# A change to a kernel

A Trainium2 kernel in raw Bass. Each change is traced through the code before it is run; then its result is given, and at the end why.

## The inputs

From the reference program:

~~~python
kernel_name = 'mk_rec_standalone_d1_rec_r8_39ba68'
~~~

The reference program's inputs, by name, type and shape:

~~~text
r_user_emb: float32 [2048, 16]
r_seq1_emb: float32 [2048, 200, 16]
r_target1_emb: float32 [2048, 16]
r_seq2_emb: float32 [2048, 200, 16]
r_target2_emb: float32 [2048, 16]
r_seq1_len: int32 [2048]
r_seq2_len: int32 [2048]
L0_rec_aW1: float32 [64, 16]
L0_rec_ab1: float32 [16]
L0_rec_aal1: float32 [16]
L0_rec_aW2: float32 [16, 8]
L0_rec_ab2: float32 [8]
L0_rec_aal2: float32 [8]
L0_rec_aW3: float32 [8, 1]
L0_rec_ab3: float32 [1]
L0_rec_mW1: float32 [80, 32]
L0_rec_mb1: float32 [32]
L0_rec_mal1: float32 [32]
L0_rec_mW2: float32 [32, 16]
L0_rec_mb2: float32 [16]
L0_rec_mal2: float32 [16]
L0_rec_mW3: float32 [16, 1]
L0_rec_mb3: float32 [1]
~~~

## The kernel

This version passes the check below. Parts that the changes do not touch are left out, as marked.

~~~python
from contextlib import ExitStack
import numpy as np
import concourse.bass as bass
from concourse import mybir
F32 = mybir.dt.float32
BF16 = mybir.dt.bfloat16
I32 = mybir.dt.int32
U16 = mybir.dt.uint16
ALU = mybir.AluOpType
ACT = mybir.ActivationFunctionType
AX_X = mybir.AxisListType.X
P = 128
B, L, D = 2048, 200, 16
AH1, AH2 = 16, 8
MH1, MH2 = 32, 16
TU = 64
NT = 2 * B // TU
NG, NU = 8, 8
COLS = NU * L
HC = COLS // 2
W2C = 2 * L
AJ = AH1 + AH2
PARTS = 3
NI, NA = 4, 2
NK = L // (NA * NI)
NC = 4
KC = -(-NK // NC)
K_OF = [0, KC, 2 * KC, NK - KC]
QJ = 8
TS = NA * KC * QJ
TW, TC, TM = 4, 8, 2
RX = 6
T_HEAD = [0, NT // 2 - 4, NT // 2]
HCOLS = [NU * t for t in T_HEAD]
C_G8 = 0
C_G16 = C_G8 + 8
C_G32 = C_G16 + 4
C_SEL = C_G32 + 4
C_M8 = C_SEL + 3
C_E16 = C_M8 + 64
C_ONE = C_E16 + P
C_IOTA = C_ONE + 256
C_END = C_IOTA + L
# ... lines 44 to 50 left out
K_END = K_B3 + 2
# ... lines 52 to 57 left out
    big = np.zeros((P, C_END), np.float32)
# ... lines 59 to 67 left out
    hot = np.zeros((P, 2, L), np.float32)
# ... lines 69 to 74 left out
def build(nc, tokens_t, tokens_r, targets, lens, heads, params, cbig, chot, y_out):
    bias1_dram = nc.dram_tensor("bias1_parts", (2, 2, PARTS, NT, 4 * 64), BF16).ap()
    bias2_dram = nc.dram_tensor("bias2_parts", (2, 2, PARTS, 2 * NT, 64), BF16).ap()
    mask_dram = nc.dram_tensor("mask_rows", (2, NG, NT, HC), BF16).ap()
    with ExitStack() as ctx:
        def sb(name, shape, dt=F32):
            return ctx.enter_context(nc.sbuf_tensor(name, shape, dt))
        def psum(name, shape):
            return ctx.enter_context(nc.psum_tensor(name, shape, F32))
        def sem(name):
            return ctx.enter_context(nc.semaphore(name))
        big = sb("big", [P, C_END])
        hot = sb("hot", [P, W2C], BF16)
        w16 = sb("w16", [P, N16])
        w2r = sb("w2r", [P, AH2 + 4])
# ... lines 90 to 97 left out
        tT = sb("tT", [P, NT * NU])
        UT = sb("UT", [P, 2, NT // 4, NU])
        Dall = sb("Dall", [P, 3, AJ])
# ... lines 101 to 104 left out
        BDc = sb("BDc", [P, NG * AJ])
# ... lines 106 to 110 left out
        beta1 = sb("beta1", [P, 1])
        W2b = sb("W2b", [P, AH2])
        BD2 = sb("BD2", [P, 32])
# ... lines 114 to 132 left out
        Mc = sb("Mc", [P, 2, 4, 2, 2 * L], BF16)
        pooled = sb("pooled", [P, NT * NU])
        X = sb("X", [P, RX, COLS])
        cb1 = sb("cb1", [P, 2, TC, 256], BF16)
        cb2 = sb("cb2", [P, 2, TC, P], BF16)
        Wt = sb("Wt", [P, 2, AJ * NU])
        Wc = sb("Wc", [P, 2, TW, AJ * NU])
        W = sb("W", [P, 2, TW, 3, 4, AH2 * NU])
        M2 = sb("M2", [P, 2, TM, HC], BF16)
        G1 = sb("G1", [P, 2, 2, HC])
        G2 = sb("G2", [P, 2, HC])
        H2 = sb("H2", [P, 2, HC])
        Hm = sb("Hm", [P, 2, HC])
# ... lines 146 to 152 left out
        x1 = psum("x1", [P, 2, 512])
        x2 = psum("x2", [P, 2, 512])
        sc = psum("sc", [P, 4, 512])
        big_in, hot_in, w16_in, k8_in, w32_in, mw1_in, b1_in, mb_in, lens_in, targets_in, users_in = (
            sem(n) for n in ("big_in", "hot_in", "w16_in", "k8_in", "w32_in", "mw1_in", "b1_in", "mb_in", "lens_in",
                             "targets_in", "users_in"))
        x_in = [sem(f"x_in{k}") for k in range(RX)]
        cb_in = [sem(f"cb_in{k}") for k in range(2)]
        w_in = [sem(f"w_in{k}") for k in range(2)]
        m_in = [sem(f"m_in{k}") for k in range(2)]
        bias_stored, mask_stored, y_stored = sem("bias_stored"), sem("mask_stored"), sem("y_stored")
        dve_chain, pool_chain = sem("dve_chain"), sem("pool_chain")
        dall_ready, t_done, ts_ready, small_done, dj_ready, bdc_ready, c_done = (
            sem(n) for n in ("dall_ready", "t_done", "ts_ready", "small_done", "dj_ready", "bdc_ready", "c_done"))
        w2_in = sem("w2_in")
        first_w = sem("first_w")
        wt_ready, head_scaled, lin2_done, mb_ready = (
            sem(n) for n in ("wt_ready", "head_scaled", "lin2_done", "mb_ready"))
        c2_evac, c3a_ready, c3b_ready, zeroed, bd2_ready, w3_ready, mask_ready, m_ready = (
            sem(n) for n in ("c2_evac", "c3a_ready", "c3b_ready", "zeroed", "bd2_ready", "w3_ready", "mask_ready",
                             "m_ready"))
        wc_ready, l1_done, silu1_done, x2_done, silu2_done, h2_done, hm_done, sc_done, ttr_done = (
            sem(n) for n in ("wc_ready", "l1_done", "silu1_done", "x2_done", "silu2_done", "h2_done", "hm_done",
                             "sc_done", "ttr_done"))
        hid1_done, hid2_done, hid3_done, hsilu1, hsilu2, hgate1, hgate2, ytanh, y_ready = (
            sem(n) for n in ("hid1_done", "hid2_done", "hid3_done", "hsilu1", "hsilu2", "hgate1", "hgate2", "ytanh",
                             "y_ready"))
        def loads_of_weights(group):
            return (group + 1) // 2 if group % 2 else group // 2
        hid1 = x1[:, :, 0:256]
        hid2 = x2[:, 0, 0:256]
        hid3 = x2[0:NG, 1, 0:256]
        block = ctx.enter_context(nc.Block())
        @block.sync
        def _(sp):
            def load_x(t):
                sp.dma_start(X[:, t % RX, :], tokens_t[t]).then_inc(x_in[t % RX], 16)
            def load_biases(group):
                k, ts = group % 2, slice(group * TC, group * TC + TC)
                for r in range(2):
                    sp.dma_start(cb1[64 * r:64 * r + 2 * PARTS, k], bias1_dram[:, r, :, ts]).then_inc(cb_in[k], 16)
                for b in range(2):
                    sp.dma_start(cb2[64 * b:64 * b + 2 * PARTS, k],
                                 bias2_dram[b, :, :, 2 * group * TC:2 * group * TC + 2 * TC]).then_inc(cb_in[k], 16)
            def spread_weights(group):
                k = group % 2
                sp.wait_ge(wc_ready, TW * group + TW)
                for g in range(NG):
                    sp.dma_start(W[16 * g:16 * g + 16, k, :, :, g % 4].rearrange("p t m n -> p (t m) n"),
                                 Wc[16 * g:16 * g + 16, k].rearrange("p t (m n) -> p (t m) n", m=3)
                                 ).then_inc(w_in[k], 16)
            def load_masks(group):
                k, t = group % 2, group * TM
                sp.dma_start(M2[:, k], mask_dram[:, :, t:t + TM].rearrange("c n t m -> (c n) (t m)").unsqueeze(1)
                             .to_broadcast([16, AH2, TM * HC])).then_inc(m_in[k], 16)
            def load_users(n):
                q, j = n // 2, n % 2
                for tp in range(2):
                    at = 64 * j + 16 * tp
                    sp.dma_start(UT[32 * q + 16 * j:32 * q + 16 * j + 16, tp],
                                 heads[at:at + 16, 0:512].rearrange("p (t c) -> p t c", c=32)[:, :, 8 * q:8 * q + 8]
                                 ).then_inc(users_in, 16)
# ... lines 215 to 228 left out
            sp.dma_start(w16[:],
                         params[0:16, 0:N16].unsqueeze(0).to_broadcast([8, 16, N16])).then_inc(w16_in, 16)
            sp.dma_start(tT[:], targets).then_inc(targets_in, 16)
            load_x(0)
            load_x(1)
            sp.wait_ge(c3a_ready, PARTS)
            for c in range(2):
                sp.dma_start(bias1_dram[c].rearrange("r n t m -> t (r n) m"),
                             C3a[c:P:2].rearrange("p r n m -> p (r n) m")).then_inc(bias_stored, 16)
            sp.wait_ge(c3b_ready, PARTS)
            sp.dma_start(bias2_dram.rearrange("b r n t m -> t (b r n) m"),
                         C3b[:].rearrange("p b r n m -> p (b r n) m")).then_inc(bias_stored, 16)
            sp.wait_ge(zeroed, 3)
            sp.wait_ge(bias_stored, 48)
            load_biases(0)
            load_x(2)
            sp.wait_ge(mask_ready, 4)
            for c in range(2):
                sp.dma_start(mask_dram[c].rearrange("n t m -> t n m")[0:TC],
                             Mc[c:2 * TC:2].rearrange("p a g b m -> p (a g) (b m)")).then_inc(mask_stored, 16)
            sp.wait_ge(mask_stored, 32)
            load_masks(0)
            for c in range(2):
                sp.dma_start(mask_dram[c].rearrange("n t m -> t n m")[TC:],
                             Mc[2 * TC + c:P:2].rearrange("p a g b m -> p (a g) (b m)")).then_inc(mask_stored, 16)
            load_masks(1)
            load_biases(1)
            for s in range(NT):
                if s % TC == 0 and s >= TC and s + TC < NT:
                    sp.wait_ge(x2_done, s)
                    load_biases(s // TC + 1)
                if s % TW == 0 and s + TW < NT:
                    if s >= TW:
                        sp.wait_ge(x2_done, s)
                    spread_weights(s // TW + 1)
                if s % TM == 0 and s >= 2 * TM and s < NT:
                    sp.wait_ge(sc_done, s - TM)
                    if s == TC:
                        sp.wait_ge(mask_stored, 64)
                    load_masks(s // TM)
                if s + 3 < NT:
                    if s + 3 >= RX:
                        sp.wait_ge(ttr_done, s + 4 - RX)
# ... lines 272 to 276 left out
            for n in range(2):
                lo, hi = T_HEAD[n] // 2, T_HEAD[n + 1] // 2
                sp.wait_ge(y_ready, n + 1)
                for z in range(2):
                    for j in range(2):
                        row = 2 * j + z
                        sp.dma_start(y_out[row:row + 1, 32 * lo:32 * hi].rearrange("o (t q u) -> (o q) t u", q=4, u=NU),
                                     yo[j:NG:2, z, lo:hi, :]).then_inc(y_stored, 16)
            sp.wait_ge(y_stored, 2 * 16 * 4)
        @block.scalar
        def _(act):
            act.dma_start(big[:], cbig).then_inc(big_in, 16)
            act.dma_start(b1r[:], params[0:1, K_B1:K_END].to_broadcast([P, AH1 + 2])).then_inc(b1_in, 16)
            act.dma_start(k8[:],
                          params[0:8, K_W8:K_W8 + 3].unsqueeze(0).to_broadcast([16, 8, 3])).then_inc(k8_in, 16)
            for b in range(2):
                for m in range(2):
                    at = 64 * b + 32 * m
                    act.dma_start(w2r[at:at + 32, :], params[AH2 * m:AH2 * m + AH2, R_W2:N16].unsqueeze(0)
                                  .to_broadcast([4, AH2, AH2 + 4])).then_inc(w2_in, 16)
            act.dma_start(hot[:].bitcast(U16), chot).then_inc(hot_in, 16)
            for c in range(2):
                act.dma_start(lens2[c:P:2],
                              lens.rearrange("(n v c i) (t g) -> n c i t v g", n=NC, c=2, i=NI, g=NG)[0, c, 0]
                              ).then_inc(lens_in, 16)
            act.wait_ge(big_in, 16)
            nc.scalar.activation(warm[:], big[:, 0:1], ACT.Silu)
            act.wait_ge(c_done, 1)
            for b in range(2):
                nc.scalar.activation(Cf2[:, b], x2[:, b, 0:P].rearrange("p (a r m) -> p r a m", a=2, r=2),
                                     ACT.Identity).then_inc(c2_evac, 1)
            for t in range(TW):
                act.wait_ge(wc_ready, t + 1)
                for g in range(4):
                    last = nc.scalar.activation(W[:, 0, t, :, g, :], Wc[:, 0, t].rearrange("p (m n) -> p m n", m=3),
                                                ACT.Identity, scale=big[:, C_G16 + g:C_G16 + g + 1])
                last.then_inc(first_w, 1)
            for s in range(NT + 1):
                for a in range(2):
                    if s < NT:
                        act.wait_ge(l1_done, 2 * s + a + 1)
                        if s >= 2:
                            act.wait_ge(x2_done, s - 1)
                        nc.scalar.activation(G1[:, s % 2, a].rearrange("p (n m) -> p n m", n=2), x1[:, :, 0:W2C],
                                             ACT.Silu).then_inc(silu1_done, 1)
                    if a == 0 and s >= 1:
                        t = s - 1
                        act.wait_ge(x2_done, t + 1)
                        if t >= 2:
                            act.wait_ge(h2_done, t - 1)
                        nc.scalar.activation(G2[:, t % 2].rearrange("p (n m) -> p n m", n=2), x2[:, :, 0:W2C],
                                             ACT.Silu).then_inc(silu2_done, 1)
            act.wait_ge(mb_in, 48)
            for r in range(2):
                nc.scalar.activation(mb_rows[64 * r:64 * r + 1, 0, :].rearrange("o (g h) -> o g h", h=MH1),
                                     mb_raw[64 * r:64 * r + 1, 0:MH1].unsqueeze(1).to_broadcast([1, 4, MH1]),
                                     ACT.Identity).then_inc(mb_ready, 1)
            nc.scalar.activation(mb_rows[0:1, 1, :].rearrange("o (g h) -> o g h", h=MH2),
                                 mb_raw[0:1, MH1:].unsqueeze(1).to_broadcast([1, 8, MH2]),
                                 ACT.Identity).then_inc(mb_ready, 1)
            for n in range(2):
                cols = slice(HCOLS[n], HCOLS[n + 1])
                act.wait_ge(hid1_done, n + 1)
                nc.scalar.activation(g1[:, :, cols], hid1[:, :, cols], ACT.Silu).then_inc(hsilu1, 1)
                act.wait_ge(hid2_done, n + 1)
                nc.scalar.activation(g2[:, cols], hid2[:, cols], ACT.Silu).then_inc(hsilu2, 1)
                act.wait_ge(hid3_done, n + 1)
                nc.scalar.activation(yt[:, cols], hid3[:, cols], ACT.Tanh, bias=mb3h[0:NG, 0:1],
                                     scale=0.5).then_inc(ytanh, 1)
        @block.vector
        def _(dve):
            count = [0]
            def chain(ins):
                count[0] += 1
                ins.then_inc(dve_chain, 1)
                dve.wait_ge(dve_chain, count[0])
            nc.vector.memset(cb1[:].rearrange("p k t m -> p (k t m)").bitcast(F32), 0.0).then_inc(zeroed, 1)
            nc.vector.memset(cb2[:].rearrange("p k t m -> p (k t m)").bitcast(F32), 0.0).then_inc(zeroed, 1)
            dve.wait_ge(w16_in, 16)
            nc.vector.tensor_tensor(Dall[:, 0, 0:AH1], w16[:, AH1:2 * AH1], w16[:, 2 * AH1:3 * AH1], ALU.subtract)
            nc.vector.tensor_copy(Dall[:, 1, 0:AH1], w16[:, 3 * AH1:4 * AH1])
            nc.vector.tensor_tensor(Dall[:, 2, 0:AH1], w16[:, 0:AH1], w16[:, 2 * AH1:3 * AH1], ALU.add)
            nc.vector.tensor_scalar(A16[:], w16[0:AH1, R_W2:R_W2 + AH2], w16[0:AH1, R_AL1:R_AL1 + 1], None, ALU.mult)
            dve.wait_ge(big_in, 16)
            dve.wait_ge(k8_in, 16)
            nc.vector.tensor_scalar(diag_b2[:], big[0:AH2, C_E16:C_E16 + AH2], k8[0:AH2, 1:2], None,
                                    ALU.mult).then_inc(dall_ready, 1)
            dve.wait_ge(t_done, 1)
            nc.vector.tensor_copy(TS4[:].rearrange("p m n -> p (m n)"), x1[0:AH1, 0, :]).then_inc(ts_ready, 1)
            dve.wait_ge(b1_in, 16)
            nc.vector.tensor_copy(cadd4[:].rearrange("p (m g k) -> p m g k", m=2, g=4),
                                  b1r[:, 0:AH1].rearrange("p (m k) -> p m k", m=2).unsqueeze(2)
                                  .to_broadcast([P, 2, 4, AH2]))
            for m in range(2):
                wide = [P, 2, 4, AH2]
                nc.vector.tensor_tensor(
                    BDc[:, 0:NG * AH1].rearrange("p (r m g k) -> p m r g k", r=2, m=2, g=4)[:, m],
                    big[:, C_G8:C_G8 + NG].rearrange("p (r g) -> p r g", r=2).unsqueeze(3).to_broadcast(wide),
                    Dall[:, 2, AH2 * m:AH2 * m + AH2].unsqueeze(1).unsqueeze(1).to_broadcast(wide), ALU.mult)
            dve.wait_ge(small_done, 1)
            nc.vector.tensor_copy(cadd[:], x1[:, 1, 3 * AH2:4 * AH2])
            chain(nc.vector.tensor_copy(Dall[:, :, AH1:AJ], x1[:, 1, 0:3 * AH2].rearrange("p (m k) -> p m k", m=3)))
            nc.vector.tensor_tensor(BDc[:, NG * AH1:].rearrange("p (g k) -> p g k", g=NG),
                                    big[:, C_G8:C_G8 + NG].unsqueeze(2).to_broadcast([P, NG, AH2]),
                                    Dall[:, 2, AH1:AJ].unsqueeze(1).to_broadcast([P, NG, AH2]),
                                    ALU.mult).then_inc(bdc_ready, 1)
            dve.wait_ge(w2_in, 4 * 16)
            chain(nc.vector.tensor_scalar(beta1[:], w2r[:, AH2 + 2:AH2 + 3], -1.0, 1.0, ALU.mult, ALU.add))
            chain(nc.vector.tensor_scalar(W2b[:], w2r[:, 0:AH2], beta1[:, 0:1], None, ALU.mult))
            nc.vector.tensor_tensor(BD2[:].rearrange("p (g k) -> p g k", g=4),
                                    big[:, C_M8:C_M8 + 64:16].unsqueeze(2).to_broadcast([P, 4, AH2]),
                                    W2b[:].unsqueeze(1).to_broadcast([P, 4, AH2]), ALU.mult).then_inc(bd2_ready, 1)
            dve.wait_ge(c_done, 1)
            chain(nc.vector.tensor_tensor(Cf1[:].rearrange("p r (v m) -> p r v m", v=4),
                                          sc[:, :, 0:P].rearrange("p v (r m) -> p r v m", r=2),
                                          cadd4[:].unsqueeze(1).unsqueeze(1).to_broadcast([P, 2, 4, 4 * AH1]), ALU.add))
            for part in range(PARTS):
                chain(nc.vector.tensor_copy(C3a[:, :, part], Cf1[:]))
                if part < PARTS - 1:
                    chain(nc.vector.tensor_tensor(Cf1[:], Cf1[:], C3a[:, :, part], ALU.subtract))
            dve.nop().then_inc(c3a_ready, PARTS)
            dve.wait_ge(lens_in, 32)
            chain(nc.vector.tensor_copy(lensf[:], lens2[:]))
            for a in range(2):
                for b in range(2):
                    nc.vector.tensor_tensor(
                        Mc[:, a, :, b, :].rearrange("p g (r l) -> p g r l", r=2),
                        big[:, C_IOTA:C_IOTA + L].unsqueeze(1).unsqueeze(1).to_broadcast([P, 4, 2, L]),
                        lensf[:, 2 * a + b, :].rearrange("p (r g) -> p g r", r=2).unsqueeze(3)
                        .to_broadcast([P, 4, 2, L]), ALU.is_lt).then_inc(mask_ready, 1)
            def gate_scales(lo, hi):
                nc.vector.tensor_scalar(is_one[:, lo:hi], al[:, lo:hi], 1.0, 2.0 ** -30, ALU.is_equal, ALU.mult)
                chain(nc.vector.tensor_scalar(beta[:, lo:hi], al[:, lo:hi], -1.0, 1.0, ALU.mult, ALU.add))
                chain(nc.vector.tensor_tensor(beta[:, lo:hi], beta[:, lo:hi], is_one[:, lo:hi], ALU.add))
                chain(nc.vector.reciprocal(inv_beta[:, lo:hi], beta[:, lo:hi]))
                chain(nc.vector.tensor_tensor(ratio[:, lo:hi], al[:, lo:hi], inv_beta[:, lo:hi], ALU.mult))
# ... lines 413 to 422 left out
            chain(nc.vector.reduce_sum(b3c[:], b3t[:], AX_X))
            nc.vector.tensor_scalar(b3s[:], big[:, C_M8:C_M8 + 64], b3c[:, 0:1], None, ALU.mult).then_inc(w3_ready, 1)
            def head_parameters():
                dve.wait_ge(w32_in, 16)
                nc.vector.tensor_copy(al[:, A_M1:A_M1 + 1], w32[:, MH2 + 1:MH2 + 2])
                chain(nc.vector.tensor_copy(al[:, A_M2:A_M2 + 1], w16[:, R_MAL2:R_MAL2 + 1]))
                gate_scales(A_M1, A_M2 + 1)
                nc.vector.tensor_scalar(W2m[:], w32[:, 0:MH2], beta[:, A_M1:A_M1 + 1], None, ALU.mult)
                nc.vector.tensor_tensor(w3m[:], w16[:, R_MW3:R_MW3 + 1], beta[:, A_M2:A_M2 + 1], ALU.mult)
                nc.vector.tensor_scalar(mb3h[:], b1r[:, AH1 + 1:AH1 + 2], 0.5, None, ALU.mult).then_inc(head_scaled, 1)
            for s in range(1, NT + 2):
# ... lines 434 to 443 left out
                if t >= 0:
                    dve.wait_ge(sc_done, t + 1)
                    for u in range(NU):
                        a, b, c = u // 4, u // 2 % 2, u % 2
                        last = nc.vector.tensor_tensor_reduce(
                            out=junk[:, u], in0=sc[:, 2 * c + a, b * L:b * L + L], in1=X[:, t % RX, u * L:u * L + L],
                            scale=1.0, scalar=0.0, op0=ALU.mult, op1=ALU.add,
                            accum_out=pooled[:, t * NU + u:t * NU + u + 1])
                    last.then_inc(ttr_done, 1)
                if s == 12:
                    head_parameters()
                if s == NT + 1:
                    for n in range(2):
                        cols = slice(HCOLS[n], HCOLS[n + 1])
                        dve.wait_ge(hsilu1, n + 1)
                        nc.vector.scalar_tensor_tensor(
                            out=h1[:, :, cols], in0=hid1[:, :, cols], scalar=ratio[:, A_M1:A_M1 + 1],
                            in1=g1[:, :, cols], op0=ALU.mult, op1=ALU.add).then_inc(hgate1, 1)
                        dve.wait_ge(hsilu2, n + 1)
                        nc.vector.scalar_tensor_tensor(
                            out=h2[:, cols], in0=hid2[:, cols], scalar=ratio[:, A_M2:A_M2 + 1],
                            in1=g2[:, cols], op0=ALU.mult, op1=ALU.add).then_inc(hgate2, 1)
                        dve.wait_ge(ytanh, n + 1)
                        nc.vector.tensor_scalar(
                            yo[:, :, T_HEAD[n] // 2:T_HEAD[n + 1] // 2, :].rearrange("p z t u -> p t z u"),
                            yt[:, cols].rearrange("p (t z u) -> p t z u", z=2, u=NU), 0.5, 0.5, ALU.mult,
                            ALU.add).then_inc(y_ready, 1)
        @block.gpsimd
        def _(pool):
            nc.gpsimd.memset(W[:, 1].rearrange("p t m g n -> p (t m g n)"), 0.0).then_inc(zeroed, 1)
            def user_weights(t):
                group = t // TW
                if t >= 2:
                    pool.wait_ge(wc_ready, t - 1)
                if group == 2:
                    pool.wait_ge(first_w, TW)
                elif group > 2:
                    pool.wait_ge(w_in[group % 2], 16 * NG * loads_of_weights(group - 2))
                of_users = tT[:].rearrange("p (v t c) -> p t v c", v=4, c=2)[:, t].unsqueeze(1)
                wide = [P, AJ, 4, 2]
                nc.gpsimd.tensor_tensor(
                    Wt[:, t % 2, :].rearrange("p (j v c) -> p j v c", v=4, c=2), of_users.to_broadcast(wide),
                    Dall[:, 1, :].unsqueeze(2).unsqueeze(3).to_broadcast(wide), ALU.mult).then_inc(wt_ready, 1)
                pool.wait_ge(wt_ready, t + 1)
                nc.gpsimd.tensor_tensor(
                    Wc[:, group % 2, t % TW, :].rearrange("p (j u) -> p j u", u=NU), Wt[:, t % 2, :].rearrange("p (j u) -> p j u", u=NU),
                    Dall[:, 0, :].unsqueeze(2).to_broadcast([P, AJ, NU]), ALU.add).then_inc(wc_ready, 1)
            def head_weights():
                pool.wait_ge(mw1_in, 5 * 16)
                for x in range(5):
                    nc.gpsimd.tensor_tensor(
                        M1[:, x, :].rearrange("p (g h) -> p g h", g=4),
                        big[:, C_G16:C_G16 + 4].unsqueeze(2).to_broadcast([P, 4, MH1]),
                        mw1[:, x, :].unsqueeze(1).to_broadcast([P, 4, MH1]), ALU.mult).then_inc(m_ready, 1)
                pool.wait_ge(head_scaled, 1)
                nc.gpsimd.tensor_tensor(
                    M2h[:].rearrange("p (g h) -> p g h", g=4),
                    big[:, C_G32:C_G32 + 4].unsqueeze(2).to_broadcast([P, 4, MH2]),
                    W2m[:].unsqueeze(1).to_broadcast([P, 4, MH2]), ALU.mult).then_inc(m_ready, 1)
                nc.gpsimd.tensor_tensor(M3[:], big[:, C_G8:C_G8 + NG], w3m[:].to_broadcast([P, NG]),
                                        ALU.mult).then_inc(m_ready, 1)
            pool.wait_ge(targets_in, 16)
            pool.wait_ge(bdc_ready, 1)
            for t in range(TW):
                user_weights(t)
            pool.wait_ge(c2_evac, 2)
            nc.gpsimd.tensor_tensor(
                Cf2[:].rearrange("p b r a (g k) -> p (b r a g) k", k=AH2),
                Cf2[:].rearrange("p b r a (g k) -> p (b r a g) k", k=AH2),
                cadd[:].unsqueeze(1).to_broadcast([P, 32, AH2]), ALU.add).then_inc(pool_chain, 1)
            flat = Cf2[:].rearrange("p b r a m -> p b r (a m)")
            for part in range(PARTS):
                pool.wait_ge(pool_chain, 2 * part + 1)
                nc.gpsimd.tensor_copy(C3b[:, :, :, part], flat).then_inc(c3b_ready, 1)
                if part < PARTS - 1:
                    pool.wait_ge(c3b_ready, part + 1)
                    nc.gpsimd.tensor_tensor(flat, flat, C3b[:, :, :, part], ALU.subtract).then_inc(pool_chain, 2)
            for t in range(TW, 2 * TW):
                user_weights(t)
            for t in range(NT):
                pool.wait_ge(m_in[t // TM % 2], 16 * (t // TM // 2 + 1))
                pool.wait_ge(h2_done, t + 1)
                if t >= 2:
                    pool.wait_ge(sc_done, t - 1)
                nc.gpsimd.tensor_tensor(Hm[:, t % 2], H2[:, t % 2], M2[:, t // TM % 2, t % TM], ALU.mult).then_inc(hm_done, 1)
                if t + 2 * TW < NT:
                    user_weights(t + 2 * TW)
                if t == 16:
                    head_weights()
        @block.tensor
        def _(pe):
            mm = nc.tensor.matmul
            whole = dict(start=True, stop=True)
            one = big[0:1, C_ONE:C_ONE + 256]
            pe.wait_ge(dall_ready, 1)
            for m in range(3):
                mm(x1[0:AH1, 0, m * P:m * P + P], Dall[0:AH1, m, 0:AH1], big[0:AH1, C_E16:C_E16 + P], **whole)
            pe.wait_ge(b1_in, 16)
            mm(x1[0:AH1, 0, 3 * P:4 * P], b1r[0:1, 0:AH1], one[:, 0:P], **whole).then_inc(t_done, 1)
            pe.wait_ge(ts_ready, 1)
            for m in range(4):
                mm(x1[:, 1, m * AH2:m * AH2 + AH2], TS4[:, m, :], A16[:], start=True, stop=m < 3)
            mm(x1[:, 1, 3 * AH2:4 * AH2], big[0:AH2, C_ONE:C_ONE + P], diag_b2[:], start=False,
               stop=True).then_inc(small_done, 1)
            pe.wait_ge(targets_in, 16)
            pe.wait_ge(bdc_ready, 1)
            for v in range(4):
                mm(sc[:, v, 0:P], tT[:, v * P:v * P + P], BDc[:, 0:P], **whole)
                last = mm(x2[:, v % 2, 64 * (v // 2):64 * (v // 2) + 64], tT[:, v * P:v * P + P], BDc[:, P:], **whole)
            last.then_inc(c_done, 1)
            pe.wait_ge(hot_in, 16)
            def weights(t, r, u, m):
                return W[64 * r:64 * r + 64, t // TW % 2, t % TW, m].rearrange("p g (k u) -> p (g k) u", u=NU)[:, :, u]
            def layer1(t, a):
                for b in range(2):
                    for m in range(2):
                        at, col = 64 * b + 32 * m, 128 * a + 64 * b + 32 * m
                        for r in range(2):
                            mm(x1[at:at + 32, r, 0:W2C], cb1[64 * r:64 * r + 64, t // TC % 2, t % TC, col:col + 32],
                               hot[64 * r:64 * r + 64, :], start=True, stop=False, skip_group_check=True)
                for c in range(2):
                    for b in range(2):
                        for m in range(2):
                            at, u = 64 * b + 32 * m, 4 * a + 2 * b + c
                            for r in range(2):
                                last = mm(x1[at:at + 32, r, c * L:c * L + L], weights(t, r, u, m),
                                          X[64 * r:64 * r + 64, t % RX, u * L:u * L + L], start=False, stop=c == 1,
                                          skip_group_check=True)
                last.then_inc(l1_done, 1)
            def linear2(t, r, b, **flags):
                for c in range(2):
                    for a in range(2):
                        q, u = 2 * c + a, 4 * a + 2 * b + c
                        last = mm(x2[32 * q:32 * q + 32, b, r * L:r * L + L], weights(t, r, u, 2),
                           X[64 * r:64 * r + 64, t % RX, u * L:u * L + L], skip_group_check=True, **flags)
                return last
            def layer2_crossed(t):
                for r in range(2):
                    last = linear2(t, r, 1 - r, start=True, stop=False)
                last.then_inc(lin2_done, 1)
            def layer2(t):
                for q in range(4):
                    for b in range(2):
                        mm(x2[32 * q:32 * q + 32, b, 0:W2C],
                           cb2[64 * b:64 * b + 64, t // TC % 2, t % TC, 32 * q:32 * q + 32], hot[64 * b:64 * b + 64, :],
                           start=False, stop=False, skip_group_check=True)
                for r in range(2):
                    linear2(t, r, r, start=False, stop=False)
                for c in range(2):
                    for a in range(2):
                        q = 2 * c + a
                        for b in range(2):
                            last = mm(x2[32 * q:32 * q + 32, b, 0:W2C].rearrange("p (r l) -> p r l", r=2),
                                      BD2[64 * b:64 * b + 64, :],
                                      G1[64 * b:64 * b + 64, t % 2, a].rearrange("p (r c l) -> p r c l", r=2, c=2)
                                      [:, :, c, :], start=False, stop=True, skip_group_check=True)
                last.then_inc(x2_done, 1)
            def score(t):
                for r in range(2):
                    for q in range(4):
                        mm(sc[64 * r:64 * r + 64, q, 0:W2C].rearrange("p (b l) -> p b l", b=2),
                           b3s[32 * q:32 * q + 32, :],
                           M2[32 * q:32 * q + 32, t // TM % 2, t % TM, :].rearrange("p (b r l) -> p b r l", b=2, r=2)[:, :, r, :],
                           start=True, stop=False, skip_group_check=True)
                for r in range(2):
                    for q in range(4):
                        last = mm(sc[64 * r:64 * r + 64, q, 0:W2C].rearrange("p (b l) -> p b l", b=2),
                                  W3s[32 * q:32 * q + 32, :],
                                  Hm[32 * q:32 * q + 32, t % 2, :].rearrange("p (b r l) -> p b r l", b=2, r=2)
                                  [:, :, r, :], start=False, stop=True, skip_group_check=True)
                last.then_inc(sc_done, 1)
            def head1(n):
                ts, cols = slice(T_HEAD[n], T_HEAD[n + 1]), slice(HCOLS[n], HCOLS[n + 1])
# ... lines 617 to 636 left out
            def head2(n):
                cols = slice(HCOLS[n], HCOLS[n + 1])
                mm(hid2[:, cols], mb_rows[0:1, 1, :], one[:, 0:HCOLS[n + 1] - HCOLS[n]], start=True, stop=False,
                   skip_group_check=True)
                pe.wait_ge(hgate1, n + 1)
                for r in range(2):
                    last = mm(hid2[64 * r:64 * r + 64, cols], M2h[:], h1[:, r, cols], start=False, stop=True,
                              skip_group_check=True)
                last.then_inc(hid2_done, 1)
            def head3(n):
                cols = slice(HCOLS[n], HCOLS[n + 1])
                pe.wait_ge(hgate2, n + 1)
                mm(hid3[:, cols], M3[:], h2[:, cols], **whole).then_inc(hid3_done, 1)
            for s in range(NT + 2):
                if 1 <= s <= NT:
                    t = s - 1
                    if t == 0:
                        pe.wait_ge(c2_evac, 2)
                    else:
                        pe.wait_ge(h2_done, t)
                    layer2_crossed(t)
                if s < NT:
                    pe.wait_ge(x_in[s % RX], 16 * (s // RX + 1))
                    if s < TW:
                        pe.wait_ge(first_w, s + 1)
                    elif s % TW == 0:
                        pe.wait_ge(w_in[s // TW % 2], 16 * NG * loads_of_weights(s // TW))
                    if s % TC == 0:
                        pe.wait_ge(cb_in[s // TC % 2], 64 * (s // TC // 2 + 1))
                    if s >= 1:
                        pe.wait_ge(silu1_done, 2 * s)
                    layer1(s, 0)
                if 1 <= s <= NT:
                    t = s - 1
                    if t == 0:
                        pe.wait_ge(bd2_ready, 1)
                    pe.wait_ge(lin2_done, t + 1)
                    pe.wait_ge(silu1_done, 2 * t + 2)
                    layer2(t)
                if s < NT:
                    pe.wait_ge(silu1_done, 2 * s + 1)
                    layer1(s, 1)
                if s == NT:
                    pe.wait_ge(users_in, 16 * 16)
                    pe.wait_ge(mb_ready, 3)
                    pe.wait_ge(m_ready, 7)
                    pe.wait_ge(ttr_done, NT // 2 + T_HEAD[1])
                    head1(0)
                if s >= 2:
                    t = s - 2
                    if t == 0:
                        pe.wait_ge(w3_ready, 1)
                    else:
                        pe.wait_ge(ttr_done, t)
                    pe.wait_ge(hm_done, t + 1)
                    score(t)
# ... lines 693 to 700 left out
def kernel(**inputs):
# ... lines 702 to 704 left out
    big, rep, hot = shape_constants()
    params = rep
    w1 = a["aW1"].reshape(4, D, AH1)
    def put(at, *columns):
        for c in columns:
            c = c.reshape(len(c), -1)
            params[:len(c), at:at + c.shape[1]] = c
            at += c.shape[1]
# ... lines 713 to 732 left out
    arrays = {
# ... lines 734 to 736 left out
        "lens": np.tile(np.repeat(of_users, NI, axis=0), (NC, 1)),
# ... lines 738 to 742 left out
    args = [nc.dram_tensor(f"in_{k}", v.shape, mybir.dt.from_np(v.dtype), kind="ExternalInput").ap()
            for k, v in arrays.items()]
    y = nc.dram_tensor("y", (4, 512), F32, kind="ExternalOutput").ap()
# ... lines 746 to 749 left out
~~~

## The check

Each version is built for the chip and then run in the instruction-level simulator with its race detector on. The run must end, and the outputs must be finite and agree with the reference within bounds. A version can fail by a data race, a semaphore race, a deadlock, NaN or inf, wrong values, a read of memory that it has not written, or a refusal by the build. The simulator fills memory that was never written with NaN and refuses most reads of bytes that still belong to an earlier tile. The race detector takes semaphore waits and drains, with what follows from them, as order. Queue order serves between TensorE's matmuls and transposes, except in the row-tile case below; on another engine it does not order a compute instruction's write after an earlier compute instruction's read, whatever the distance. It also counts as data races, when nothing orders them, two engines on one PSUM bank and 32-partition quadrant, reads included; two matmuls from different row tiles of one tiling mode into one bank and quadrant; and two Pool instructions in which different Q7 cores both read or both write the same 16 partitions, the cores being counted from each operand's start partition. A wait on an engine's compute instruction covers its earlier compute instructions. Most reads of SBUF or PSUM bytes last written under another tensor's name are refused, padding included.

## Change 1, to the kernel above

~~~diff
--- before.py
+++ after.py
@@ -29,6 +29,8 @@
 QJ = 8
 TS = NA * KC * QJ
 TW, TC, TM = 4, 8, 2
+RW, RC, RM = 3, 2, 3
+LEAD = 3 * TW
 RX = 6
 T_HEAD = [0, NT // 2 - 4, NT // 2]
 HCOLS = [NU * t for t in T_HEAD]
@@ -133,12 +135,12 @@
         Mc = sb("Mc", [P, 2, 4, 2, 2 * L], BF16)
         pooled = sb("pooled", [P, NT * NU])
         X = sb("X", [P, RX, COLS])
-        cb1 = sb("cb1", [P, 2, TC, 256], BF16)
-        cb2 = sb("cb2", [P, 2, TC, P], BF16)
+        cb1 = sb("cb1", [P, RC, TC, 256], BF16)
+        cb2 = sb("cb2", [P, RC, TC, P], BF16)
         Wt = sb("Wt", [P, 2, AJ * NU])
-        Wc = sb("Wc", [P, 2, TW, AJ * NU])
-        W = sb("W", [P, 2, TW, 3, 4, AH2 * NU])
-        M2 = sb("M2", [P, 2, TM, HC], BF16)
+        Wc = sb("Wc", [P, RW, TW, AJ * NU])
+        W = sb("W", [P, RW, TW, 3, 4, AH2 * NU])
+        M2 = sb("M2", [P, RM, TM, HC], BF16)
         G1 = sb("G1", [P, 2, 2, HC])
         G2 = sb("G2", [P, 2, HC])
         H2 = sb("H2", [P, 2, HC])
@@ -157,15 +159,15 @@
             sem(n) for n in ("big_in", "hot_in", "w16_in", "k8_in", "w32_in", "mw1_in", "b1_in", "mb_in", "lens_in",
                              "targets_in", "users_in"))
         x_in = [sem(f"x_in{k}") for k in range(RX)]
-        cb_in = [sem(f"cb_in{k}") for k in range(2)]
-        w_in = [sem(f"w_in{k}") for k in range(2)]
-        m_in = [sem(f"m_in{k}") for k in range(2)]
+        cb_in = [sem(f"cb_in{k}") for k in range(RC)]
+        w_in = [sem(f"w_in{k}") for k in range(RW)]
+        m_in = [sem(f"m_in{k}") for k in range(RM)]
         bias_stored, mask_stored, y_stored = sem("bias_stored"), sem("mask_stored"), sem("y_stored")
         dve_chain, pool_chain = sem("dve_chain"), sem("pool_chain")
         dall_ready, t_done, ts_ready, small_done, dj_ready, bdc_ready, c_done = (
             sem(n) for n in ("dall_ready", "t_done", "ts_ready", "small_done", "dj_ready", "bdc_ready", "c_done"))
         w2_in = sem("w2_in")
-        first_w = sem("first_w")
+        first_w, bdc1_ready, c1_done = sem("first_w"), sem("bdc1_ready"), sem("c1_done")
         wt_ready, head_scaled, lin2_done, mb_ready = (
             sem(n) for n in ("wt_ready", "head_scaled", "lin2_done", "mb_ready"))
         c2_evac, c3a_ready, c3b_ready, zeroed, bd2_ready, w3_ready, mask_ready, m_ready = (
@@ -178,7 +180,7 @@
             sem(n) for n in ("hid1_done", "hid2_done", "hid3_done", "hsilu1", "hsilu2", "hgate1", "hgate2", "ytanh",
                              "y_ready"))
         def loads_of_weights(group):
-            return (group + 1) // 2 if group % 2 else group // 2
+            return group // RW + (group % RW > 0)
         hid1 = x1[:, :, 0:256]
         hid2 = x2[:, 0, 0:256]
         hid3 = x2[0:NG, 1, 0:256]
@@ -188,21 +190,21 @@
             def load_x(t):
                 sp.dma_start(X[:, t % RX, :], tokens_t[t]).then_inc(x_in[t % RX], 16)
             def load_biases(group):
-                k, ts = group % 2, slice(group * TC, group * TC + TC)
+                k, ts = group % RC, slice(group * TC, group * TC + TC)
                 for r in range(2):
                     sp.dma_start(cb1[64 * r:64 * r + 2 * PARTS, k], bias1_dram[:, r, :, ts]).then_inc(cb_in[k], 16)
                 for b in range(2):
                     sp.dma_start(cb2[64 * b:64 * b + 2 * PARTS, k],
                                  bias2_dram[b, :, :, 2 * group * TC:2 * group * TC + 2 * TC]).then_inc(cb_in[k], 16)
-            def spread_weights(group):
-                k = group % 2
+            def spread_weights(group, quarter):
+                k = group % RW
                 sp.wait_ge(wc_ready, TW * group + TW)
-                for g in range(NG):
+                for g in range(2 * quarter, 2 * quarter + 2):
                     sp.dma_start(W[16 * g:16 * g + 16, k, :, :, g % 4].rearrange("p t m n -> p (t m) n"),
                                  Wc[16 * g:16 * g + 16, k].rearrange("p t (m n) -> p (t m) n", m=3)
                                  ).then_inc(w_in[k], 16)
             def load_masks(group):
-                k, t = group % 2, group * TM
+                k, t = group % RM, group * TM
                 sp.dma_start(M2[:, k], mask_dram[:, :, t:t + TM].rearrange("c n t m -> (c n) (t m)").unsqueeze(1)
                              .to_broadcast([16, AH2, TM * HC])).then_inc(m_in[k], 16)
             def load_users(n):
@@ -229,8 +231,9 @@
             sp.dma_start(w16[:],
                          params[0:16, 0:N16].unsqueeze(0).to_broadcast([8, 16, N16])).then_inc(w16_in, 16)
             sp.dma_start(tT[:], targets).then_inc(targets_in, 16)
+            sp.wait_ge(big_in, 16)
+            sp.wait_ge(k8_in, 16)
             load_x(0)
-            load_x(1)
             sp.wait_ge(c3a_ready, PARTS)
             for c in range(2):
                 sp.dma_start(bias1_dram[c].rearrange("r n t m -> t (r n) m"),
@@ -241,31 +244,35 @@
             sp.wait_ge(zeroed, 3)
             sp.wait_ge(bias_stored, 48)
             load_biases(0)
-            load_x(2)
+            load_x(1)
             sp.wait_ge(mask_ready, 4)
             for c in range(2):
                 sp.dma_start(mask_dram[c].rearrange("n t m -> t n m")[0:TC],
                              Mc[c:2 * TC:2].rearrange("p a g b m -> p (a g) (b m)")).then_inc(mask_stored, 16)
+            for quarter in range(4):
+                spread_weights(1, quarter)
             sp.wait_ge(mask_stored, 32)
             load_masks(0)
+            load_x(2)
             for c in range(2):
                 sp.dma_start(mask_dram[c].rearrange("n t m -> t n m")[TC:],
                              Mc[2 * TC + c:P:2].rearrange("p a g b m -> p (a g) (b m)")).then_inc(mask_stored, 16)
-            load_masks(1)
             load_biases(1)
             for s in range(NT):
-                if s % TC == 0 and s >= TC and s + TC < NT:
-                    sp.wait_ge(x2_done, s)
-                    load_biases(s // TC + 1)
-                if s % TW == 0 and s + TW < NT:
-                    if s >= TW:
-                        sp.wait_ge(x2_done, s)
-                    spread_weights(s // TW + 1)
-                if s % TM == 0 and s >= 2 * TM and s < NT:
-                    sp.wait_ge(sc_done, s - TM)
-                    if s == TC:
+                if s % TM == 0 and s + TM < NT:
+                    if s + TM >= RM * TM:
+                        sp.wait_ge(sc_done, s + 2 * TM - RM * TM)
+                    if s + TM == TC:
                         sp.wait_ge(mask_stored, 64)
-                    load_masks(s // TM)
+                    load_masks(s // TM + 1)
+                group, quarter = (s + 5) // TW, (s + 5) % TW
+                if 2 <= group < NT // TW:
+                    if quarter == 0 and group >= RW:
+                        sp.wait_ge(x2_done, TW * (group + 1 - RW))
+                    spread_weights(group, quarter)
+                if s % TC == 3 and s > TC and s + 5 < NT:
+                    sp.wait_ge(x2_done, s + 5 - TC)
+                    load_biases((s + 5) // TC)
                 if s + 3 < NT:
                     if s + 3 >= RX:
                         sp.wait_ge(ttr_done, s + 4 - RX)
@@ -355,24 +362,25 @@
             dve.wait_ge(w16_in, 16)
             nc.vector.tensor_tensor(Dall[:, 0, 0:AH1], w16[:, AH1:2 * AH1], w16[:, 2 * AH1:3 * AH1], ALU.subtract)
             nc.vector.tensor_copy(Dall[:, 1, 0:AH1], w16[:, 3 * AH1:4 * AH1])
-            nc.vector.tensor_tensor(Dall[:, 2, 0:AH1], w16[:, 0:AH1], w16[:, 2 * AH1:3 * AH1], ALU.add)
+            chain(nc.vector.tensor_tensor(Dall[:, 2, 0:AH1], w16[:, 0:AH1], w16[:, 2 * AH1:3 * AH1], ALU.add))
             nc.vector.tensor_scalar(A16[:], w16[0:AH1, R_W2:R_W2 + AH2], w16[0:AH1, R_AL1:R_AL1 + 1], None, ALU.mult)
             dve.wait_ge(big_in, 16)
             dve.wait_ge(k8_in, 16)
             nc.vector.tensor_scalar(diag_b2[:], big[0:AH2, C_E16:C_E16 + AH2], k8[0:AH2, 1:2], None,
                                     ALU.mult).then_inc(dall_ready, 1)
+            for m in range(2):
+                wide = [P, 2, 4, AH2]
+                ins = nc.vector.tensor_tensor(
+                    BDc[:, 0:NG * AH1].rearrange("p (r m g k) -> p m r g k", r=2, m=2, g=4)[:, m],
+                    big[:, C_G8:C_G8 + NG].rearrange("p (r g) -> p r g", r=2).unsqueeze(3).to_broadcast(wide),
+                    Dall[:, 2, AH2 * m:AH2 * m + AH2].unsqueeze(1).unsqueeze(1).to_broadcast(wide), ALU.mult)
+            ins.then_inc(bdc1_ready, 1)
             dve.wait_ge(t_done, 1)
             nc.vector.tensor_copy(TS4[:].rearrange("p m n -> p (m n)"), x1[0:AH1, 0, :]).then_inc(ts_ready, 1)
             dve.wait_ge(b1_in, 16)
             nc.vector.tensor_copy(cadd4[:].rearrange("p (m g k) -> p m g k", m=2, g=4),
                                   b1r[:, 0:AH1].rearrange("p (m k) -> p m k", m=2).unsqueeze(2)
                                   .to_broadcast([P, 2, 4, AH2]))
-            for m in range(2):
-                wide = [P, 2, 4, AH2]
-                nc.vector.tensor_tensor(
-                    BDc[:, 0:NG * AH1].rearrange("p (r m g k) -> p m r g k", r=2, m=2, g=4)[:, m],
-                    big[:, C_G8:C_G8 + NG].rearrange("p (r g) -> p r g", r=2).unsqueeze(3).to_broadcast(wide),
-                    Dall[:, 2, AH2 * m:AH2 * m + AH2].unsqueeze(1).unsqueeze(1).to_broadcast(wide), ALU.mult)
             dve.wait_ge(small_done, 1)
             nc.vector.tensor_copy(cadd[:], x1[:, 1, 3 * AH2:4 * AH2])
             chain(nc.vector.tensor_copy(Dall[:, :, AH1:AJ], x1[:, 1, 0:3 * AH2].rearrange("p (m k) -> p m k", m=3)))
@@ -380,13 +388,7 @@
                                     big[:, C_G8:C_G8 + NG].unsqueeze(2).to_broadcast([P, NG, AH2]),
                                     Dall[:, 2, AH1:AJ].unsqueeze(1).to_broadcast([P, NG, AH2]),
                                     ALU.mult).then_inc(bdc_ready, 1)
-            dve.wait_ge(w2_in, 4 * 16)
-            chain(nc.vector.tensor_scalar(beta1[:], w2r[:, AH2 + 2:AH2 + 3], -1.0, 1.0, ALU.mult, ALU.add))
-            chain(nc.vector.tensor_scalar(W2b[:], w2r[:, 0:AH2], beta1[:, 0:1], None, ALU.mult))
-            nc.vector.tensor_tensor(BD2[:].rearrange("p (g k) -> p g k", g=4),
-                                    big[:, C_M8:C_M8 + 64:16].unsqueeze(2).to_broadcast([P, 4, AH2]),
-                                    W2b[:].unsqueeze(1).to_broadcast([P, 4, AH2]), ALU.mult).then_inc(bd2_ready, 1)
-            dve.wait_ge(c_done, 1)
+            dve.wait_ge(c1_done, 1)
             chain(nc.vector.tensor_tensor(Cf1[:].rearrange("p r (v m) -> p r v m", v=4),
                                           sc[:, :, 0:P].rearrange("p v (r m) -> p r v m", r=2),
                                           cadd4[:].unsqueeze(1).unsqueeze(1).to_broadcast([P, 2, 4, 4 * AH1]), ALU.add))
@@ -395,6 +397,12 @@
                 if part < PARTS - 1:
                     chain(nc.vector.tensor_tensor(Cf1[:], Cf1[:], C3a[:, :, part], ALU.subtract))
             dve.nop().then_inc(c3a_ready, PARTS)
+            dve.wait_ge(w2_in, 4 * 16)
+            chain(nc.vector.tensor_scalar(beta1[:], w2r[:, AH2 + 2:AH2 + 3], -1.0, 1.0, ALU.mult, ALU.add))
+            chain(nc.vector.tensor_scalar(W2b[:], w2r[:, 0:AH2], beta1[:, 0:1], None, ALU.mult))
+            nc.vector.tensor_tensor(BD2[:].rearrange("p (g k) -> p g k", g=4),
+                                    big[:, C_M8:C_M8 + 64:16].unsqueeze(2).to_broadcast([P, 4, AH2]),
+                                    W2b[:].unsqueeze(1).to_broadcast([P, 4, AH2]), ALU.mult).then_inc(bd2_ready, 1)
             dve.wait_ge(lens_in, 32)
             chain(nc.vector.tensor_copy(lensf[:], lens2[:]))
             for a in range(2):
@@ -470,15 +478,15 @@
                             ALU.add).then_inc(y_ready, 1)
         @block.gpsimd
         def _(pool):
-            nc.gpsimd.memset(W[:, 1].rearrange("p t m g n -> p (t m g n)"), 0.0).then_inc(zeroed, 1)
+            nc.gpsimd.memset(W[:, 1:].rearrange("p k t m g n -> p (k t m g n)"), 0.0).then_inc(zeroed, 1)
             def user_weights(t):
                 group = t // TW
                 if t >= 2:
                     pool.wait_ge(wc_ready, t - 1)
-                if group == 2:
+                if t == RW * TW:
                     pool.wait_ge(first_w, TW)
-                elif group > 2:
-                    pool.wait_ge(w_in[group % 2], 16 * NG * loads_of_weights(group - 2))
+                elif group > RW:
+                    pool.wait_ge(w_in[group % RW], 16 * NG * loads_of_weights(group - RW))
                 of_users = tT[:].rearrange("p (v t c) -> p t v c", v=4, c=2)[:, t].unsqueeze(1)
                 wide = [P, AJ, 4, 2]
                 nc.gpsimd.tensor_tensor(
@@ -486,7 +494,7 @@
                     Dall[:, 1, :].unsqueeze(2).unsqueeze(3).to_broadcast(wide), ALU.mult).then_inc(wt_ready, 1)
                 pool.wait_ge(wt_ready, t + 1)
                 nc.gpsimd.tensor_tensor(
-                    Wc[:, group % 2, t % TW, :].rearrange("p (j u) -> p j u", u=NU), Wt[:, t % 2, :].rearrange("p (j u) -> p j u", u=NU),
+                    Wc[:, group % RW, t % TW, :].rearrange("p (j u) -> p j u", u=NU), Wt[:, t % 2, :].rearrange("p (j u) -> p j u", u=NU),
                     Dall[:, 0, :].unsqueeze(2).to_broadcast([P, AJ, NU]), ALU.add).then_inc(wc_ready, 1)
             def head_weights():
                 pool.wait_ge(mw1_in, 5 * 16)
@@ -518,16 +526,20 @@
                 if part < PARTS - 1:
                     pool.wait_ge(c3b_ready, part + 1)
                     nc.gpsimd.tensor_tensor(flat, flat, C3b[:, :, :, part], ALU.subtract).then_inc(pool_chain, 2)
-            for t in range(TW, 2 * TW):
+            ahead = 2 * TW
+            for t in range(TW, ahead):
                 user_weights(t)
             for t in range(NT):
-                pool.wait_ge(m_in[t // TM % 2], 16 * (t // TM // 2 + 1))
+                pool.wait_ge(m_in[t // TM % RM], 16 * (t // TM // RM + 1))
                 pool.wait_ge(h2_done, t + 1)
                 if t >= 2:
                     pool.wait_ge(sc_done, t - 1)
-                nc.gpsimd.tensor_tensor(Hm[:, t % 2], H2[:, t % 2], M2[:, t // TM % 2, t % TM], ALU.mult).then_inc(hm_done, 1)
-                if t + 2 * TW < NT:
-                    user_weights(t + 2 * TW)
+                nc.gpsimd.tensor_tensor(Hm[:, t % 2], H2[:, t % 2], M2[:, t // TM % RM, t % TM],
+                                        ALU.mult).then_inc(hm_done, 1)
+                for _ in range(2):
+                    if ahead < min(NT, t + 1 + LEAD):
+                        user_weights(ahead)
+                        ahead += 1
                 if t == 16:
                     head_weights()
         @block.tensor
@@ -540,26 +552,29 @@
                 mm(x1[0:AH1, 0, m * P:m * P + P], Dall[0:AH1, m, 0:AH1], big[0:AH1, C_E16:C_E16 + P], **whole)
             pe.wait_ge(b1_in, 16)
             mm(x1[0:AH1, 0, 3 * P:4 * P], b1r[0:1, 0:AH1], one[:, 0:P], **whole).then_inc(t_done, 1)
+            pe.wait_ge(targets_in, 16)
+            pe.wait_ge(bdc1_ready, 1)
+            for v in range(4):
+                last = mm(sc[:, v, 0:P], tT[:, v * P:v * P + P], BDc[:, 0:P], **whole)
+            last.then_inc(c1_done, 1)
             pe.wait_ge(ts_ready, 1)
             for m in range(4):
                 mm(x1[:, 1, m * AH2:m * AH2 + AH2], TS4[:, m, :], A16[:], start=True, stop=m < 3)
             mm(x1[:, 1, 3 * AH2:4 * AH2], big[0:AH2, C_ONE:C_ONE + P], diag_b2[:], start=False,
                stop=True).then_inc(small_done, 1)
-            pe.wait_ge(targets_in, 16)
             pe.wait_ge(bdc_ready, 1)
             for v in range(4):
-                mm(sc[:, v, 0:P], tT[:, v * P:v * P + P], BDc[:, 0:P], **whole)
                 last = mm(x2[:, v % 2, 64 * (v // 2):64 * (v // 2) + 64], tT[:, v * P:v * P + P], BDc[:, P:], **whole)
             last.then_inc(c_done, 1)
             pe.wait_ge(hot_in, 16)
             def weights(t, r, u, m):
-                return W[64 * r:64 * r + 64, t // TW % 2, t % TW, m].rearrange("p g (k u) -> p (g k) u", u=NU)[:, :, u]
+                return W[64 * r:64 * r + 64, t // TW % RW, t % TW, m].rearrange("p g (k u) -> p (g k) u", u=NU)[:, :, u]
             def layer1(t, a):
                 for b in range(2):
                     for m in range(2):
                         at, col = 64 * b + 32 * m, 128 * a + 64 * b + 32 * m
                         for r in range(2):
-                            mm(x1[at:at + 32, r, 0:W2C], cb1[64 * r:64 * r + 64, t // TC % 2, t % TC, col:col + 32],
+                            mm(x1[at:at + 32, r, 0:W2C], cb1[64 * r:64 * r + 64, t // TC % RC, t % TC, col:col + 32],
                                hot[64 * r:64 * r + 64, :], start=True, stop=False, skip_group_check=True)
                 for c in range(2):
                     for b in range(2):
@@ -585,7 +600,7 @@
                 for q in range(4):
                     for b in range(2):
                         mm(x2[32 * q:32 * q + 32, b, 0:W2C],
-                           cb2[64 * b:64 * b + 64, t // TC % 2, t % TC, 32 * q:32 * q + 32], hot[64 * b:64 * b + 64, :],
+                           cb2[64 * b:64 * b + 64, t // TC % RC, t % TC, 32 * q:32 * q + 32], hot[64 * b:64 * b + 64, :],
                            start=False, stop=False, skip_group_check=True)
                 for r in range(2):
                     linear2(t, r, r, start=False, stop=False)
@@ -603,7 +618,7 @@
                     for q in range(4):
                         mm(sc[64 * r:64 * r + 64, q, 0:W2C].rearrange("p (b l) -> p b l", b=2),
                            b3s[32 * q:32 * q + 32, :],
-                           M2[32 * q:32 * q + 32, t // TM % 2, t % TM, :].rearrange("p (b r l) -> p b r l", b=2, r=2)[:, :, r, :],
+                           M2[32 * q:32 * q + 32, t // TM % RM, t % TM, :].rearrange("p (b r l) -> p b r l", b=2, r=2)[:, :, r, :],
                            start=True, stop=False, skip_group_check=True)
                 for r in range(2):
                     for q in range(4):
@@ -660,9 +675,9 @@
                     if s < TW:
                         pe.wait_ge(first_w, s + 1)
                     elif s % TW == 0:
-                        pe.wait_ge(w_in[s // TW % 2], 16 * NG * loads_of_weights(s // TW))
+                        pe.wait_ge(w_in[s // TW % RW], 16 * NG * loads_of_weights(s // TW))
                     if s % TC == 0:
-                        pe.wait_ge(cb_in[s // TC % 2], 64 * (s // TC // 2 + 1))
+                        pe.wait_ge(cb_in[s // TC % RC], 64 * (s // TC // RC + 1))
                     if s >= 1:
                         pe.wait_ge(silu1_done, 2 * s)
                     layer1(s, 0)
~~~

### Trace

1. Hunks in order.
- Constants RW=3, RC=2, RM=3 and LEAD=12 are added.
- Wc, W and M2 gain a third slot. cb1 and cb2 stay at two.
- w_in and m_in become three semaphores each. bdc1_ready and c1_done are new, and loads_of_weights is rewritten.
- SP: slot indices change, spread_weights is cut into quarters, load_x(0) waits on big_in and k8_in, prologue loads move, and the loop schedule is new.
- DVE: one Dall write is chained, the first BDc half moves up, beta1/W2b/BD2 move down, and c_done becomes c1_done.
- Pool: the memset covers W[:, 1:], the waits in user_weights change, and the `ahead` counter appears.
- PE: the sc matmuls move before ts_ready, and slot indices change.

2. Space. W grows by 12288 bytes per partition, Wc by 3072 and M2 by 3200, which is 18560 in all. The printed large buffers (X 38400, W 36864, G1 12800, Mc 12800, G2/H2/Hm 19200, cb 12288, Wc 9216, M2 9600) and the printed smaller ones come to about 163 KB. The Trainium skill's SBUF page gives about 208 KiB usable. The remaining declarations are left out. Four more semaphores are added.

3. DVE prologue. Does BDc read Dall[:, 2] before it lands? `chain(nc.vector.tensor_tensor(Dall[:, 2, 0:AH1]...` waits for it, and big_in is waited before the BDc ops. `ins.then_inc(bdc1_ready, 1)` sits on the m=1 op, and its completion covers the m=0 op. The Dall[:, 0] and Dall[:, 1] writes precede the same chain.

4. PE prologue. `sc[:, v, 0:P]` reads BDc[:, 0:128] after bdc1_ready and tT after targets_in. DVE later writes BDc[:, 128:], which is disjoint. While these matmuls write the sc banks, DVE copies x1 bank 0 into TS4, and x1 and sc hold different banks. Next, `pe.wait_ge(ts_ready, 1)` precedes the x1 bank 1 matmuls. DVE reads that bank after small_done, and PE waits bdc_ready before it goes on, so layer1(0) cannot overwrite x1 under DVE.

5. What depended on DVE's removed c_done wait? Cf1 reads sc only, and c1_done is on the last sc matmul. No later matmul touches sc until score(0), which waits w3_ready, after Cf1. x2 goes to ACT, which still has `act.wait_ge(c_done, 1)`, and layer2_crossed(0) waits c2_evac 2. cadd4 and cadd come before the chained Dall copy, so Cf1 reads landed data. Pool reads cadd after bdc_ready. The moved beta1 and W2b keep w2_in and their own chains, and BD2 keeps bd2_ready, which PE waits at t=0.

6. SP prologue. Can the waits form a cycle? big_in and k8_in come from ACT DMAs issued with no wait before them. c3a_ready needs PE's c1 matmuls, and c3b_ready needs c2_evac; neither needs X. `spread_weights(1, quarter)` waits wc_ready 8. Pool makes tiles 4..7 before its main loop, so it needs no mask, and this ends. SP has already passed zeroed 3, so the DMA writes into W slot 1 follow the memset.

7. Memset. W[:, 1:] is a contiguous tail of 2*4*3*4*64 elements, and `p k t m g n` matches its dimensions. Slot 0 is fully written by ACT with the C_G16 masks. The off-diagonal zeros of slot 2 therefore exist, and PE meets them through zeroed, then SP, then w_in[2].

8. Load counts. Slot 0 is spread first for group 3: 3//3+0=1. Group 6 gives 2. Slot 1: group 1 gives 0+1=1, group 4 gives 2. Slot 2: group 2 gives 1, group 5 gives 2. Eight DMAs per group make 128, equal to 16*NG. The quarters run at s=4g-5..4g-2:
- group 2 at s=3..6
- group 3 at 7..10
- group 15 at 55..58

At s=0..2 the group is 1 and is skipped. At s=59 it is 16 and is skipped. No group is missed or doubled.

9. W reuse. Group 3 at s=7 waits x2_done 4. layer2(3) comes after layer1(3,1) in PE order, so tiles 0..3 are finished with slot 0. Group 4 at s=11 waits 8. In that order PE has already passed its wait for group g-3, so later increments cannot meet it. Quarters 1..3 follow on the same SP stream.

10. Wc reuse. Tiles 8..11 use the fresh slot 2. At t=12 Pool waits first_w 4, covering ACT's slot 0 reads, and tiles 13..15 follow that wait on Pool. Tile 16 rewrites slot 1 after w_in[1] >= 128, meaning spread(1) is complete. Tile 20 waits w_in[2] >= 128. Tile 24 waits w_in[0] >= 128*loads(3)=128. Could spread(4) raise w_in[1] early? It waits wc_ready 20, made after those waits.

11. Does the pacing lock up? Pool's ahead goes 8 to 10 after t=0, 12 after t=1, 14, 16 after t=3, then 17 after t=4, the t+13 limit. SP at s=3 needs wc_ready 12, so Pool t=1, which needs h2_done 2. PE reaches that with X up to tile 2, already loaded, and m_in[0]=16. In the middle, s=4g-5 needs 4g+4=s+9, so Pool t=s-4, whose X and weights were issued earlier. In the other direction, Pool tile 4g is written at t=4g-12 and wants spread(g-3), issued by s=4g-14. At s=55 wc_ready 64 comes at Pool t=51. No cycle appears.

12. Masks. load_masks(g) runs at s=2g-2. For g=3, s=4 waits sc_done 2, so tiles 0 and 1 are scored. For g=31, s=60 waits 58, covering tiles 56 and 57 of group 28. score also follows hm_done, so Pool's reads of M2 are over, and Pool's m_in wait precedes them. The wait value 16*(t//2//3+1) gives 16 for tile 5 and 32 for tile 6. Groups 1..3 read DRAM rows below TC, stored under mask_stored 32. Group 4 at s=6 first waits 64. sc_done s-2 means PE step s-1, whose X was issued at s-4.

13. Biases. load_biases(2) at s=11 waits x2_done 8, covering both layers of tiles 0..7, and PE wants it at 16. The last is s=51, group 7, waiting 48. s=59 fails the bound. cb_in counts are unchanged.

14. X. load_x(1) and load_x(2) only move, and each still comes before the loop. The load_x line inside the loop is left out, but its ttr_done wait is printed: tile s+3 follows ttr_done s-2, covering tile s-3 in that slot.

15. Pool's paired user_weights. Wt[t%2] is rewritten after wc_ready t-1, the reader of tile t-2. Both operands start at partition 0, so each core keeps its own partitions. The count ends at 64, so every tile is produced once.

16. Forecast. No fault was followed to a failure. The riskiest new access is tile 12 onward and group 3 reusing slot 0 of Wc and W. `pool.wait_ge(first_w, TW)` and `sp.wait_ge(x2_done, TW * (group + 1 - RW))` close it. The early sc read is closed by c1_done. What remains is the unseen space total and the lines left out. A pass is expected.

Verdict before the run: it passes the check (chance of passing: 90 in 100).

### Result

The version passed the check. It also gave the right result on a Trainium2 chip.

## Why change 1 passed

A near version failed with a data race:

~~~text
RaceCondition: Single-core race (core 0)
READ(Dall) without proper synchronization with prior op WRITE(Dall) which is DVE instruction #5, but this READ is only synchronized with DVE instructions through #0.
Prior Instruction I-1150 : DVE TensorTensor out=[dt.float32@Dall_set+48:[[72, 128], [1, 16]]] in=[dt.float32@w16_set:[[76, 128], [1, 16]], dt.float32@w16_set+32:[[76, 128], [1, 16]]] op=AluOpType.add 
Current Instruction I-1155 : DVE TensorTensor out=[dt.float32@BDc_set:[[192, 128], [64, 2], [1, 32]]] in=[dt.float32@big_set:[[667, 128], [1, 8], [0, 8]], dt.float32@Dall_set+48:[[72, 128], [0, 2], [0, 4], [1, 8]]] op=AluOpType.mult 
~~~

From that version to this one:

~~~diff
--- before.py
+++ after.py
@@ -253,6 +253,5 @@
                 spread_weights(1, quarter)
             sp.wait_ge(mask_stored, 32)
-            for group in range(2):
-                load_masks(group)
+            load_masks(0)
             load_x(2)
             for c in range(2):
@@ -261,10 +260,10 @@
             load_biases(1)
             for s in range(NT):
-                if s + 4 < NT and s % TM == 0:
-                    if s // TM + 2 >= RM:
-                        sp.wait_ge(sc_done, s + 4 - RM * TM)
-                    if s + 4 == TC:
+                if s % TM == 0 and s + TM < NT:
+                    if s + TM >= RM * TM:
+                        sp.wait_ge(sc_done, s + 2 * TM - RM * TM)
+                    if s + TM == TC:
                         sp.wait_ge(mask_stored, 64)
-                    load_masks(s // TM + 2)
+                    load_masks(s // TM + 1)
                 group, quarter = (s + 5) // TW, (s + 5) % TW
                 if 2 <= group < NT // TW:
@@ -364,5 +363,5 @@
             nc.vector.tensor_tensor(Dall[:, 0, 0:AH1], w16[:, AH1:2 * AH1], w16[:, 2 * AH1:3 * AH1], ALU.subtract)
             nc.vector.tensor_copy(Dall[:, 1, 0:AH1], w16[:, 3 * AH1:4 * AH1])
-            nc.vector.tensor_tensor(Dall[:, 2, 0:AH1], w16[:, 0:AH1], w16[:, 2 * AH1:3 * AH1], ALU.add)
+            chain(nc.vector.tensor_tensor(Dall[:, 2, 0:AH1], w16[:, 0:AH1], w16[:, 2 * AH1:3 * AH1], ALU.add))
             nc.vector.tensor_scalar(A16[:], w16[0:AH1, R_W2:R_W2 + AH2], w16[0:AH1, R_AL1:R_AL1 + 1], None, ALU.mult)
             dve.wait_ge(big_in, 16)
~~~

The riskiest move takes the first 128 of BDc's 192 columns ahead of `dve.wait_ge(t_done, 1)`. In the passing kernel that wait stood between the write of `Dall[:, 2, 0:AH1]` and the BDc products. PE signals `t_done` only after `dall_ready`, which a later DVE instruction increments, so it covered the Dall write.

After the move, `big_in` and `k8_in` order only DMAs. The order now comes from `chain(nc.vector.tensor_tensor(Dall[:, 2, 0:AH1], ...))`, which increments `dve_chain` and waits for it.

The near version lacks this `chain`. Its message names the pair: I-1150, the add into `Dall_set+48`, and I-1155, the multiply into BDc that reads `Dall_set+48`, synchronized with DVE only through #0. The deciding rule is in the check's text and the message: waits and drains give order, and DVE queue order does not serve.

The Trainium skill's VectorE page also says that a same-engine read-after-write needs more than the DRAIN. It adds that one intervening DVE op removed the stale read in its measurements. Two ops stand between here, so harm on a chip from the near version is unclear and not run.

The mask schedule differs too, but the message does not concern it. The longer rings hold through `sc_done`, `x2_done`, `first_w` and `w_in`.

The trace in hindsight. The forecast was right. Step 3 decided it: it asked whether BDc reads `Dall[:, 2]` before it lands and closed that with the `chain`, exactly the line whose absence made the near version race. Step 16 nevertheless ranked the reuse of slot 0 in Wc and W as riskiest; the near run shows that the race detector refuses the Dall read without that wait. Recounted: the growth of 18560 bytes, quarters at s=4g-5 to 4g-2, `ahead` reaching 17 after t=4, and mask waits of 2 at s=4 and 58 at s=60. The word "half" in step 1 is loose, since the part of BDc that moves is 128 of 192 columns.

The pass settles the open space total of step 2 and, for the simulator, the deadlock question of steps 6 and 11. Step 2 did not count the tensors whose declarations are left out. Step 14 rested on a left-out `load_x` line after its printed wait.

To carry over. When a Vector instruction is moved ahead of a cross-engine wait, check whether that wait was also what ordered its reads after earlier writes on the same engine, and find the wait or explicit drain that now does so.
